# A change to a kernel

A Trainium2 kernel in raw Bass. Each change is traced through the code before it is run; then its result is given, and at the end why.

## The inputs

From the reference program:

~~~python
kernel_name = 'mk_conv_preact_d2_conv_nchw32_r4_d6d470'
~~~

The reference program's inputs, by name, type and shape:

~~~text
x: float32 [8, 32, 64, 64]
L0_conv_W_ih_f: float32 [64, 32]
L0_conv_W_hh_f: float32 [64, 16]
L0_conv_b_ih_f: float32 [64]
L0_conv_b_hh_f: float32 [64]
L0_conv_W_ih_b: float32 [64, 32]
L0_conv_W_hh_b: float32 [64, 16]
L0_conv_b_ih_b: float32 [64]
L0_conv_b_hh_b: float32 [64]
L0_conv_W_lin: float32 [32, 32]
L0_conv_b_lin: float32 [32]
L1_conv_conv_w: float32 [32, 32, 3, 3]
L1_conv_conv_b: float32 [32]
L1_conv_offx_dw_w: float32 [32, 1, 3, 3]
L1_conv_offx_dw_b: float32 [32]
L1_conv_offx_bn_g: float32 [32]
L1_conv_offx_bn_b: float32 [32]
L1_conv_offx_pw_w: float32 [9, 32, 1, 1]
L1_conv_offx_pw_b: float32 [9]
L1_conv_offy_dw_w: float32 [32, 1, 3, 3]
L1_conv_offy_dw_b: float32 [32]
L1_conv_offy_bn_g: float32 [32]
L1_conv_offy_bn_b: float32 [32]
L1_conv_offy_pw_w: float32 [9, 32, 1, 1]
L1_conv_offy_pw_b: float32 [9]
L1_conv_dscx_w: float32 [32, 32, 9]
L1_conv_dscy_w: float32 [32, 32, 9]
L1_conv_fus_w: float32 [32, 96, 1, 1]
L1_conv_fus_bn_g: float32 [32]
L1_conv_fus_bn_b: float32 [32]
~~~

## The kernel

This version passes the check below. Parts that the changes do not touch are left out, as marked.

~~~python
import concourse.bass as bass
from concourse import mybir
from contextlib import ExitStack
F32 = mybir.dt.float32
BF16 = mybir.dt.bfloat16
P = 128
Q = 4
C = 32
S = 64
PIX = S * S
L = 2 * PIX
HID = 16
K = 9
SEQ = 2 * S
DQ = Q * HID
GROUP = 4
NG = S // GROUP
ROWS = 8
CH = ROWS * S
NCH = L // CH
PAD = S + 2
PARTS = 3
ONE_ROW = 3 * C + PARTS * K
NROW = ONE_ROW + 2
HROWS = ROWS // 2
SL = HROWS * S
NSEL = Q * 4 + 2
GN_EPS = 1e-5
BN_EPS = 1e-5
GN1, GN2, BN, BNF = range(4)
(V_BLIN, V_CONVB, V_FG, V_FB, V_G1, V_G2) = range(6)
V_DWB, V_BNG, V_BNB, V_PWB = 6, 8, 10, 12
NVEC = 14
def build(nc, x, wx, whh, wlin, gate_bias, gate_ind, cw, fus, dsc, dwd, pw, dm, vec, avg, sel, pos, out):
    ACT = mybir.ActivationFunctionType
    ALU = mybir.AluOpType
    AX = mybir.AxisListType
    ds = bass.ds
    ctx = ExitStack()
    with ctx:
        def sb(name, shape, dt=F32):
            return ctx.enter_context(nc.sbuf_tensor(name, shape, dt))
        def sem(name):
            return ctx.enter_context(nc.semaphore(name))
        xs = sb("xs", [P, L])
        img = sb("img", [P, 2 * PAD * PAD])
# ... lines 47 to 50 left out
        vecs = sb("vecs", [P, NVEC])
        avgs = sb("avgs", [P, 3, P])
# ... lines 53 to 55 left out
        stats = sb("stats", [P, NCH, 6])
        small = sb("small", [P, 41])
        mv = small[:, 0:4].rearrange("p (n a) -> p n a", a=2)
        nt = small[:, 4:20].rearrange("p (a n) -> p a n", n=2)
        coef = small[:, 20:40].rearrange("p (i a n) -> p i a n", a=2, n=2)
        cbias = small[:, 40:41]
        psum = ctx.enter_context(nc.psum_tensor("psum", [P, 8 * CH], F32))
        ps = [psum[:, i * CH:(i + 1) * CH] for i in range(8)]
        xv = xs[:, :].rearrange("p (b f t) -> p b f t", b=2, f=S)
        xg = img[:, 0:L].rearrange("p (b f t) -> p b f t", b=2, f=S)
        pad = img[:, :].rearrange("p (b h w) -> p b h w", b=2, h=PAD)
        acc = seq[:, 0:L]
# ... lines 68 to 70 left out
        def region(n):
            nonlocal o
            o += n
            return wide[:, o - n:o]
# ... lines 75 to 93 left out
        h_x = wide[:, 0:L]
        h_y = wide[:, L:2 * L]
        hxv = h_x.rearrange("p (b h w) -> p b h w", b=2, h=S)
        hyt = h_y.rearrange("p (b w h) -> p b w h", b=2, w=S)
        def hy_chunk(n, rows=slice(0, P)):
            r0 = n % (NCH // 2) * ROWS
            return hyt[rows, n // (NCH // 2), :, r0:r0 + ROWS]
# ... lines 101 to 116 left out
        stats_hy = of[:, L // 2 + 2 * K * C:L // 2 + 2 * K * C + NCH * 6].rearrange("p (n s) -> p n s", s=6)
# ... lines 118 to 120 left out
        mean_in = sem("mean_in"); mean_out = sem("mean_out"); dev_in = sem("dev_in")
        var_out = sem("var_out"); sqrt_in = sem("sqrt_in"); sqrt_out = sem("sqrt_out")
        norm_done = sem("norm_done"); link = sem("link")
        xg_ready = sem("xg_ready"); x1_act = sem("x1_act"); gb_ready = sem("gb_ready"); gb_zero = sem("gb_zero"); halved = sem("halved")
        gates_ready = [sem(f"gates_ready{b}") for b in range(2)]
        sig_ready = [sem(f"sig_ready{b}") for b in range(2)]
        prod_ready = [sem(f"prod_ready{b}") for b in range(2)]
        c_ready = [sem(f"c_ready{b}") for b in range(2)]
        tc_ready = [sem(f"tc_ready{b}") for b in range(2)]
        h_ready = [sem(f"h_ready{b}") for b in range(2)]
        xst_ready = sem("xst_ready"); x_used = sem("x_used")
        hf_stored = sem("hf_stored"); h_stored = sem("h_stored"); h_last = sem("h_last")
        pool_turn = sem("pool_turn")
        lin_ready = sem("lin_ready"); x1_ready = sem("x1_ready")
        fuse_mm = sem("fuse_mm"); zeroed = sem("zeroed"); fuse_ev = sem("fuse_ev"); pool_chain = sem("pool_chain")
        pad_zero = sem("pad_zero"); pad_ready = [sem(f"pad_ready{b}") for b in range(2)]
        conv_mm = sem("conv_mm"); conv_ev = sem("conv_ev"); hx_mm = sem("hx_mm"); hx_ev = sem("hx_ev")
        hy_mm = sem("hy_mm"); hy_ev = sem("hy_ev")
        relu_x = sem("relu_x"); relu_y = sem("relu_y")
        off_mm, part1, rest1, part2, rest2, part3 = ([sem(f"{n}{a}") for a in "xy"]
                                                     for n in ("off_mm", "part1", "rest1", "part2", "rest2", "part3"))
        y8_zero = sem("y8_zero"); y8_half = sem("y8_half"); y8_read = sem("y8_read"); v8_ready = sem("v8_ready")
        xc_ready = sem("xc_ready"); oc_ready = sem("oc_ready"); d_ready = sem("d_ready"); d_read = sem("d_read"); v_ready = sem("v_ready")
        y_ready = sem("y_ready"); y_read = sem("y_read"); y8_ready = sem("y8_ready")
        out_ready = sem("out_ready"); out_read = sem("out_read"); fin_relu = sem("fin_relu"); fin_ready = sem("fin_ready")
        def pad_rows(b, row, dy, dx, n):
            return pad[:, b, ds(row + dy, n), dx:dx + S]
        def stream_gates(b, j):
            c0 = (4 * (j // GROUP) + 2 * b) * CH
            return psum[:, c0:c0 + 2 * CH].rearrange("p (g f t) -> p g f t", g=4, f=GROUP)[:, :, j % GROUP]
        UNROLL = 2 * GROUP
        HATS = 9
        def hat_tile(par, i):
            return v8[:, par, :, :] if i == 8 else vt[:, par, i // 2, 2 * (i % 2):2 * (i % 2) + 2, :]
        USES, Y8_USE = 10, 0
        def use_bank(par, u):
            return ps[(0, 2, 1)[u % 3] if par == 0 else (2, 0, 1)[u % 3]]
        def use_free(par, u):
            return (-2, 0, -1)[u] if u < 3 else u - 2
        def hat_use(i):
            return i if i < Y8_USE else i + 1
        Y_BANK, O_BANK = (3, 4, 5, 6), 7
        PAIRS = 5
        NORM_BANK = 7
        PLACES = {0: 0, 2: 1, 1: 2}
        TURN = (0, 2, 1)
        CONV_ROUNDS, made = [], [0, 0, 0]
        for m in range(3 * NCH // 4):
            kinds = (0, 2, 1, TURN[m % 3])
            CONV_ROUNDS.append([])
            for j in kinds:
                CONV_ROUNDS[m].append((j, made[j]))
                made[j] += 1
        X_PLACE = {n: i for jobs in CONV_ROUNDS for i, (j, n) in enumerate(jobs) if j == 1}
        def conv_bank(m, i):
            return ps[4 * (m % 2) + i]
        ROUNDS = 4
        RC = NCH // ROUNDS
        FUSED_AT = K * C
        BY_ACT = tuple(range(1, NCH, 3))
        def by_act(n):
            return sum(1 for m in BY_ACT if m <= n)
        def by_dve(n):
            return n + 1 - by_act(n)
        block = ctx.enter_context(nc.Block())
        def load_x(queue, n, qs):
            b, rows = n // 2, slice((n % 2) * S // 2, (n % 2 + 1) * S // 2)
            for q in qs:
                queue.dma_start(xv[C * q:C * q + C, b, rows], x[2 * q + b, :, rows, :]).then_inc(x_in[n], 16)
        def store_out(queue, c, qs, landed):
            b, h0 = c // 4, 16 * (c % 4)
            for q in qs:
                queue.dma_start(out[2 * q + b, :, h0:h0 + 16, :],
                                fin.rearrange("p (b h w) -> p b h w", b=2, h=S)[C * q:C * q + C, b, h0:h0 + 16]
                                ).then_inc(landed, 16)
        @block.sync
        def _(sp):
            for n in range(4):
                load_x(sp, n, (0, 1))
            sp.dma_start(wx_s, wx).then_inc(lstm_in, 16)
            sp.dma_start(whh_s, whh).then_inc(lstm_in, 16)
            sp.dma_start(wlin_s, wlin).then_inc(lstm_in, 16)
            sp.wait_ge(lin_ready, NCH)
            sp.dma_start(dmask, dm.bitcast(BF16)).then_inc(dmask_in, 16)
            sp.wait_ge(conv_ev, NCH)
            sp.wait_ge(norm_done, BN + 1)
            for a in range(2):
                sp.dma_start(ob[a][ONE_ROW + 1:ONE_ROW + 2, :], pos.bitcast(BF16)).then_inc(pos_in, 16)
            for c in range(8):
                sp.wait_ge(fin_ready, c + 1)
                store_out(sp, c, (0, 1), stored)
            sp.wait_ge(stored, 16 * 8 * 2)
        @block.gpsimd
        def _(pool):
            chain = [0]
            def step(ins):
                chain[0] += 1
                ins.then_inc(pool_chain, 1)
                pool.wait_ge(pool_chain, chain[0])
# ... lines 220 to 224 left out
            nc.gpsimd.nop().then_inc(h_stored, 2)
            def stage_x(rows, rows_b, par):
                nc.gpsimd.tensor_copy(xst[:, par, 0].rearrange("p f (b t) -> p f b t", b=2),
                                      xg[:, :, rows, :].rearrange("p b f t -> p f b t"))
                nc.gpsimd.tensor_copy(xst[:, par, 1, ::-1].rearrange("p f (b t) -> p f b t", b=2),
                                      xg[:, :, rows_b, :].rearrange("p b f t -> p f b t")).then_inc(xst_ready, 1)
            def store_h(rows, rows_b, par, count, stores, staged):
                for b in range(2):
                    pool.wait_ge(h_ready[b], count)
                pool.wait_ge(xst_ready, staged)
                pool.sem_inc(pool_turn, 1)
                tile = hst[:, par * GROUP:(par + 1) * GROUP]
                nc.gpsimd.tensor_copy(hall[0:DQ, rows].rearrange("p f b t -> p f (b t)"), tile[0:DQ]).then_inc(hf_stored, 1)
                pool.wait_ge(hf_stored, stores)
                pool.sem_inc(pool_turn, 1)
                nc.gpsimd.tensor_copy(hall[DQ:P, rows_b].rearrange("p f b t -> p f (b t)"), tile[DQ:P, ::-1]
                                      ).then_inc(h_stored, 1)
            def halve(w, by):
                return nc.gpsimd.tensor_scalar(w, w, by, 1.0, ALU.mult, ALU.mult)
# ... lines 244 to 263 left out
            pool.wait_ge(x_used, NG)
            nc.gpsimd.memset(pad[:, :, 0:PAD:PAD - 1, :], 0.0).then_inc(pad_zero, 1)
            nc.gpsimd.memset(pad[:, :, 1:1 + S, 0:PAD:PAD - 1], 0.0).then_inc(pad_zero, 1)
            for a in range(2):
                pool.wait_ge(off_mm[a], 2 * ROUNDS)
            def last_hat(par):
                nc.gpsimd.tensor_scalar(v8[:, par], v8[:, par], 1.0, 1.0, ALU.min, ALU.subtract).then_inc(v8_ready, 1)
            def chunk(a, b, r, g, fresh):
                for par in range(2):
# ... lines 273 to 278 left out
                    if not fresh:
                        pool.wait_ge(d_read, r * (2 * USES) + (2 * USES * g + USES * par - USES))
                    nc.gpsimd.tensor_copy(xc[:, par, :].rearrange("p (r n) -> p r n", r=HROWS), src).then_inc(xc_ready, 1)
                    if not fresh:
                        last_hat(par)
# ... lines 284 to 304 left out
        def _(act):
            for n in range(4):
                load_x(act, n, (2, 3))
            act.dma_start(vecs[:, :], vec).then_inc(misc_in, 16)
            act.dma_start(avgs[:, :, :], avg).then_inc(misc_in, 16)
            act.dma_start(gb_f, gate_bias).then_inc(lstm_in, 16)
            act.wait_ge(gb_zero, 1)
            act.dma_start(gi_b[0:12, :], gate_ind.bitcast(BF16)).then_inc(lstm_in, 16)
            def norm_sqrt(i, n):
                act.wait_ge(sqrt_in, i + 1)
                nc.scalar.activation(nt[:, 3, 0:n], nt[:, 2, 0:n], ACT.Sqrt).then_inc(sqrt_out, 1)
            norm_sqrt(GN1, 2)
            act.wait_ge(norm_done, GN1 + 1)
            nc.scalar.activation(xg[:, 1], xv[:, 1], ACT.Identity, bias=coef[:, GN1, 1, 1:2],
                                 scale=coef[:, GN1, 0, 1:2]).then_inc(xg_ready, 1)
            act.dma_start(dsc_s, dsc).then_inc(conv_in, 16)
            act.dma_start(f23_s[:, 0:3, :], fus[1]).then_inc(conv_in, 16)
            act.dma_start(cw_s, cw).then_inc(conv_in, 16)
            act.dma_start(fus_s, fus[0]).then_inc(conv_in, 16)
            act.dma_start(pws[:, :, :], pw).then_inc(conv_in, 16)
            act.dma_start(dwd_s, dwd).then_inc(conv_in, 16)
            act.dma_start(sels[:, :, :], sel.bitcast(BF16)).then_inc(conv_in, 16)
            def gate_functions(b, j, count):
                act.wait_ge(gates_ready[b], count)
                nc.scalar.activation(cells[:, b, 0:4, :], stream_gates(b, j), ACT.Tanh).then_inc(sig_ready[b], 1)
            def cell_tanh(b, count):
                act.wait_ge(c_ready[b], count)
                nc.scalar.activation(tc_[:, b], cells[:, b, 4, :], ACT.Tanh, scale=0.5).then_inc(tc_ready[b], 1)
            def act_step(j, count):
                for b in range(2):
                    gate_functions(b, j, count)
                    cell_tanh(b, count)
            for st in range(S):
                act_step(st % UNROLL, st + 1)
            for n in BY_ACT:
                act.wait_ge(lin_ready, n + 1)
                nc.scalar.activation(xv[:, :, 4 * n:4 * n + 4, :].rearrange("p b f t -> p f b t"),
                                     ps[4 + n % 3][:, :].rearrange("p (f b t) -> p f b t", f=4, b=2), ACT.Identity,
                                     bias=vecs[:, V_BLIN:V_BLIN + 1]).then_inc(x1_act, 1)
            for a in range(2):
                act.wait_ge(fuse_mm, a + 1)
                nc.scalar.activation(wc[:, a, :], ps[a][:, 0:K * C], ACT.Copy, scale=-1.0).then_inc(fuse_ev, 1)
            for n in range(3):
                m = min(4, K - 4 * n) * P
                at = FUSED_AT if n == 2 else 0
                last = nc.scalar.activation(of[:, K * P + 4 * P * n:K * P + 4 * P * n + m], ps[(2, 3, 0)[n]][:, at:at + m], ACT.Copy)
            nc.scalar.activation(cbias, ps[1][:, K * C:K * C + 1], ACT.Copy).then_inc(fuse_ev, 1)
            norm_sqrt(GN2, 2)
            act.wait_ge(norm_done, GN2 + 1)
            act.wait_ge(pad_zero, 2)
            nc.scalar.activation(pad[:, 1, 1:1 + S, 1:1 + S], xv[:, 1], ACT.Identity, bias=coef[:, GN2, 1, 1:2],
                                 scale=coef[:, GN2, 0, 1:2]).then_inc(pad_ready[1], 1)
            for m, jobs in enumerate(CONV_ROUNDS):
                for i, (j, n) in enumerate(jobs):
                    if j == 1:
                        continue
                    made_by, done = (conv_mm, conv_ev) if j == 0 else (hy_mm, hy_ev)
                    bias = cbias if j == 0 else vecs[:, V_DWB + 1:V_DWB + 2]
                    def evacuate(own, at):
                        src = conv_bank(m, i)[at, :]
                        if j == 2:
                            to, src = hy_chunk(n, own), src.rearrange("p (h w) -> p w h", h=ROWS)
                        else:
                            to = acc[own, n * CH:(n + 1) * CH]
                        return nc.scalar.activation(to, src, ACT.Identity, bias=bias[at, 0:1])
                    act.wait_ge(made_by, n + 1)
                    if i == PLACES[j]:
                        last = evacuate(slice(0, P), slice(0, P))
                    else:
                        for q in range(Q):
                            at, own = C * ((q + i) % Q), C * ((q + PLACES[j]) % Q)
                            last = evacuate(slice(own, own + C), slice(at, at + C))
                    last.then_inc(done, 1)
            norm_sqrt(BN, 2)
            def relu_y_round(rd):
                v = h_y[:, rd * RC * CH:(rd + 1) * RC * CH]
                nc.scalar.activation(v, v, ACT.Relu, bias=coef[:, BN, 1, 1:2], scale=coef[:, BN, 0, 1:2]
                                     ).then_inc(relu_y, 1)
            def parts_x(rd):
                for ready, done in ((off_mm[0], part1[0]), (rest1[0], part2[0]), (rest2[0], part3[0])):
                    for n in range(2):
                        act.wait_ge(ready, 2 * rd + n + 1)
                        nc.scalar.activation(ob[0][0:ONE_ROW + 1, (RC * rd + 2 * n) * CH:(RC * rd + 2 * n + 2) * CH],
                                             psum[0:ONE_ROW + 1, 2 * n * CH:(2 * n + 2) * CH], ACT.Identity,
                                             bias=vecs[0:ONE_ROW + 1, V_PWB:V_PWB + 1]).then_inc(done, 1)
                    if done is part1[0] and rd + 1 < ROUNDS:
                        relu_y_round(rd + 1)
            act.wait_ge(norm_done, BN + 1)
            relu_y_round(0)
            for rd in range(ROUNDS):
                parts_x(rd)
            act.wait_ge(y8_zero, 1)
            with act.Fori(0, 2 * NCH) as g:
                for par in range(2):
                    act.wait_ge(y8_ready, g * 2 + (par + 1))
                    nc.scalar.activation(y8[0:S, par, :, 0:Q:2, :], use_bank(par, Y8_USE)[0:S, 0:2 * HROWS * C].rearrange(
                        "p (r q m) -> p r q m", r=HROWS, q=2), ACT.Copy).then_inc(d_read, 1)
                    for i in range(HATS):
                        act.wait_ge(d_ready, g * (2 * HATS) + (par * HATS + i + 1))
                        nc.scalar.activation(hat_tile(par, i), use_bank(par, hat_use(i)).rearrange("p (q n) -> p q n", q=2),
                                             ACT.Abs).then_inc(d_read, 1)
            norm_sqrt(BNF, 1)
            act.wait_ge(norm_done, BNF + 1)
            for c in range(8):
                v = ds(c * (L // 8), L // 8)
                nc.scalar.activation(fin[:, v], acc[:, v], ACT.Relu, bias=coef[:, BNF, 1, 0:1],
                                     scale=coef[:, BNF, 0, 0:1]).then_inc(fin_relu, 1)
        @block.vector
        def _(dve):
            chain = [0]
            def step(ins):
                chain[0] += 1
                ins.then_inc(link, 1)
                dve.wait_ge(link, chain[0])
            def norm(i, n, eps, gamma, beta):
# ... lines 420 to 423 left out
                gm, gv = ps[NORM_BANK][:, 0:n], ps[NORM_BANK][:, 8:8 + n]
                v.tensor_copy(t[0], m).then_inc(mean_in, 1)
                dve.wait_ge(mean_out, i + 1)
                step(v.tensor_copy(t[6], gm))
                step(v.tensor_tensor(t[1], m, t[6], ALU.subtract))
                step(v.tensor_tensor(t[1], t[1], t[1], ALU.mult))
                v.tensor_tensor(t[1], t[1], var, ALU.add).then_inc(dev_in, 1)
                dve.wait_ge(var_out, i + 1)
                v.tensor_scalar(t[2], gv, float(eps), None, ALU.add).then_inc(sqrt_in, 1)
                dve.wait_ge(sqrt_out, i + 1)
                step(v.reciprocal(t[4], t[3]))
# ... lines 435 to 446 left out
                dve.wait_ge(norm_done, i + 1)
            def stats_of(src, b, lo=0, hi=NCH // 2):
                for r in range(lo, hi):
                    n = b * (NCH // 2) + r
                    last = nc.vector.bn_stats(stats[:, n, :], src(b, r))
                return last
            def aggregate(n):
                for j in range(n):
                    k = NCH // n
                    last = nc.vector.bn_aggr(mv[:, j, :], stats[:, j * k:(j + 1) * k, :])
                step(last)
# ... lines 458 to 465 left out
            nc.vector.tensor_scalar(xg[:, 0], xv[:, 0], coef[:, GN1, 0, 0:1], coef[:, GN1, 1, 0:1],
                                    ALU.mult, ALU.add).then_inc(xg_ready, 1)
            dve.wait_ge(lstm_in, 16 * 5)
            dve.wait_ge(gb_zero, 1)
# ... lines 470 to 473 left out
            nc.vector.scalar_tensor_tensor(gb_b[0:12, :], gb_2, vecs[0:12, V_G2:V_G2 + 1], gb_r,
                                           ALU.mult, ALU.add).then_inc(gb_ready, 1)
            dve.wait_ge(xg_ready, 2)
            nc.vector.tensor_copy(xst[:, 0, 0].rearrange("p f (b t) -> p f b t", b=2),
# ... lines 478 to 483 left out
            def cell(b, count):
                dve.wait_ge(sig_ready[b], count)
                nc.vector.scalar_tensor_tensor(prod[:, b].rearrange("p (g n) -> p g n", g=2), cells[:, b, 1:3, :], 1.0,
                                               cells[:, b, 0:5:4, :], ALU.add, ALU.mult).then_inc(prod_ready[b], 1)
                dve.wait_ge(prod_ready[b], count)
                nc.vector.scalar_tensor_tensor(cells[:, b, 4, :], prod[:, b, S:2 * S], 0.5, prod[:, b, 0:S],
                                               ALU.mult, ALU.add).then_inc(c_ready[b], 1)
            def hidden(b, j, count, group=None):
                if group is not None:
                    dve.wait_ge(h_stored, group)
                dve.wait_ge(tc_ready[b], count)
                nc.vector.scalar_tensor_tensor(hst[:, j, b * S:(b + 1) * S], cells[:, b, 3, :], 1.0, tc_[:, b],
                                               ALU.add, ALU.mult).then_inc(h_ready[b], 1)
            def dve_step(j, count, group):
                for b in range(2):
                    cell(b, count)
                    hidden(b, j, count, group if b == 0 and j % GROUP == 0 else None)
# ... lines 501 to 509 left out
            def stats_x1(c):
                dve.wait_ge(x1_ready, 2 * by_dve(2 * c + 1))
                dve.wait_ge(x1_act, by_act(2 * c + 1))
                for b in range(2):
                    last = nc.vector.bn_stats(stats[:, b * (NCH // 2) + c, :], flat(xs)(b, c))
                return last
            for n in range(NCH):
                if n not in BY_ACT:
                    dve.wait_ge(lin_ready, n + 1)
                    for b in range(2):
                        xr = xv[:, b, 4 * n:4 * n + 4, :]
                        nc.vector.scalar_tensor_tensor(
                            xr, ps[4 + n % 3][:, :].rearrange("p (f b t) -> p b f t", f=4, b=2)[:, b],
                            vecs[:, V_BLIN:V_BLIN + 1], xr, ALU.add, ALU.add).then_inc(x1_ready, 1)
                if n % 2 == 0 and n > 0:
                    stats_x1(n // 2 - 1)
            step(stats_x1(NCH // 2 - 1))
            aggregate(2)
            norm(GN2, 2, GN_EPS, None, None)
            dve.wait_ge(pad_zero, 2)
            nc.vector.tensor_scalar(pad[:, 0, 1:1 + S, 1:1 + S], xv[:, 0], coef[:, GN2, 0, 0:1],
                                    coef[:, GN2, 1, 0:1], ALU.mult, ALU.add).then_inc(pad_ready[0], 1)
            for m, jobs in enumerate(CONV_ROUNDS):
                for i, (j, n) in enumerate(jobs):
                    if j == 1:
                        v = h_x[:, n * CH:(n + 1) * CH]
                        dve.wait_ge(hx_mm, n + 1)
                        nc.vector.tensor_scalar(v, conv_bank(m, i)[:, :], vecs[:, V_DWB:V_DWB + 1], None, ALU.add
                                                ).then_inc(hx_ev, 1)
                for j, n in jobs:
                    if j == 2:
                        dve.wait_ge(hy_ev, n + 1)
                        last = nc.vector.bn_stats(stats_hy[:, n, :], hy_chunk(n))
                for j, n in jobs:
                    if j == 1:
                        dve.wait_ge(hx_ev, n + 1)
                        last = nc.vector.bn_stats(stats[:, n, :], h_x[:, n * CH:(n + 1) * CH])
            step(last)
            nc.vector.bn_aggr(mv[:, 0, :], stats[:, :, :])
            step(nc.vector.bn_aggr(mv[:, 1, :], stats_hy))
            norm(BN, 2, BN_EPS, vecs[:, V_BNG:V_BNG + 2], vecs[:, V_BNB:V_BNB + 2])
            def relu_round(rd):
                v = h_x[:, rd * RC * CH:(rd + 1) * RC * CH]
                step(nc.vector.tensor_scalar(v, v, coef[:, BN, 0, 0:1], coef[:, BN, 1, 0:1], ALU.mult, ALU.add))
                nc.vector.tensor_scalar(v, v, 0.0, None, ALU.max).then_inc(relu_x, 1)
            def parts_y(rd):
                for ready, done in ((off_mm[1], part1[1]), (rest1[1], part2[1]), (rest2[1], part3[1])):
                    for n in range(2):
                        dve.wait_ge(ready, 2 * rd + n + 1)
                        nc.vector.tensor_scalar(ob[1][0:ONE_ROW + 1, (RC * rd + 2 * n) * CH:(RC * rd + 2 * n + 2) * CH],
                                                psum[0:ONE_ROW + 1, (RC + 2 * n) * CH:(RC + 2 * n + 2) * CH],
                                                vecs[0:ONE_ROW + 1, V_PWB + 1:V_PWB + 2], None, ALU.add).then_inc(done, 1)
                    if done is part1[1] and rd + 1 < ROUNDS:
                        relu_round(rd + 1)
# ... lines 564 to 566 left out
            nc.vector.nop().then_inc(out_read, 2)
            def hats(r, g, par, between=None):
                for k in range(PAIRS - 1):
                    if k == 0:
# ... lines 571 to 580 left out
            def evac_y(r, g, par, q):
                dve.wait_ge(y_ready, r * (2 * Q) + (g * 2 * Q + par * Q + q + 2))
                nc.vector.tensor_copy(yt[:, par, q:q + 2], psum[:, Y_BANK[q] * CH:(Y_BANK[q] + 2) * CH].rearrange(
                    "p (q r m) -> p q r m", q=2, r=HROWS)).then_inc(y_read, 1)
            def gather(a, b, r, par, count, before=None):
                dve.wait_ge(out_ready, count)
                if before is not None:
                    dve.wait_ge(out_read, count + 1)
                r4, o = ds(r * ROWS + HROWS * par, HROWS), ps[O_BANK][:, 0:SL]
                v = accv[:, b, r4, :] if a == 0 else accv[:, b, :, r4]
                o = o.rearrange("p (r n) -> p r n" if a == 0 else "p (r n) -> p n r", r=HROWS)
                nc.vector.tensor_tensor(v, o, v, ALU.add).then_inc(out_read, 1)
                if before is not None:
                    column_stats(*before)
            def column_stats(b, r):
                return nc.vector.bn_stats(stats_y[:, ds(r + b * (NCH // 2), 1), :].rearrange("p o s -> p (o s)"),
                                          accv[:, b, :, ds(r * ROWS, ROWS)])
# ... lines 598 to 602 left out
                    def chunk(r, rprev, ahead):
                        if ahead:
                            before = (a, b, rprev, 1, r * 2 + 2 * g0)
                        elif g0:
                            last = (g0 // 8 - 1) % 2
                            before = ((g0 // 8 - 1) // 2, last, 7, 1, 2 * g0)
                        else:
                            before = None
                        hats(r, g0, 0, before)
                        hats(r, g0, 1, (a, b, r, 0, r * 2 + (2 * g0 + 1),
                                        None if a == 0 else (b, rprev) if ahead else (0, 7) if b == 1 else None))
# ... lines 614 to 616 left out
            gather(1, 1, 7, 1, 2 * 2 * NCH)
            dve.wait_ge(out_read, 2 + 2 * 2 * NCH)
            step(column_stats(1, 7))
            step(nc.vector.bn_aggr(mv[:, 0, :], stats_y))
            norm(BNF, 1, BN_EPS, vecs[:, V_FG:V_FG + 1], vecs[:, V_FB:V_FB + 1])
            for c in range(8):
                v = ds(c * (L // 8), L // 8)
                dve.wait_ge(fin_relu, c + 1)
                nc.vector.tensor_tensor(fin[:, v], fin[:, v], xs[:, v], ALU.add).then_inc(fin_ready, 1)
        @block.tensor
        def _(pe):
            mm = nc.tensor.matmul
            def norm_mm(i, n):
                m = avgs[:, 0 if i <= GN2 else 1, :]
                pe.wait_ge(mean_in, i + 1)
                mm(ps[NORM_BANK][:, 0:n], m, nt[:, 0, 0:n], start=True, stop=True).then_inc(mean_out, 1)
                pe.wait_ge(dev_in, i + 1)
                mm(ps[NORM_BANK][:, 8:8 + n], m, nt[:, 1, 0:n], start=True, stop=True).then_inc(var_out, 1)
            pe.wait_ge(misc_in, 32)
            norm_mm(GN1, 2)
            def gates_x(b, g, par, group):
                bank = ps[4 * par + 2 * b + g // 2]
                if b == 0 and g == 0:
                    pe.wait_ge(xst_ready, group)
                if g % 2 == 0:
                    for d in range(2):
                        mm(bank[DQ * d:DQ * d + DQ, :], gb_b[:, DQ * d:DQ * d + DQ],
                           gi_b[:, g * GROUP * S:(g + 2) * GROUP * S], start=True, stop=False)
                for d in range(2):
                    last = mm(bank[DQ * d:DQ * d + DQ, (g % 2) * GROUP * S:(g % 2 + 1) * GROUP * S], wx_s[:, d, g, :],
                              xst[:, par, d, :, b * S:(b + 1) * S], start=False, stop=(g % 2 == 1))
                if b == 1 and g == 3:
                    last.then_inc(x_used, 1)
            def gates_h(b, j, count):
                pe.wait_ge(h_ready[b], count)
                gates = stream_gates(b, j)
                for g in range(4):
                    for d in range(2):
                        half = slice(DQ * d, DQ * d + DQ)
                        last = mm(gates[half, g], whh_s[:, g, half],
                                  hst[:, (j - 1) % UNROLL, b * S:(b + 1) * S], start=False, stop=True,
                                  skip_group_check=True)
                last.then_inc(gates_ready[b], 1)
# ... lines 660 to 665 left out
            def pe_step(j, count, group):
                for b in range(2):
                    gates_h(b, j, count)
                    if group is not None:
                        gates_x(b, j % GROUP, 1 - j // GROUP, group)
# ... lines 671 to 675 left out
            FUSED = (2, 3, 0)
            def fuse(t):
                at = FUSED_AT if t == K - 1 else (t % 4) * P
                mm(ps[FUSED[t // 4]][:, at:at + P], cw_s[:, t, :], fus_s, start=(t % 4 == 0 and t < K - 1), stop=(t % 4 == 3))
                if t == K - 1:
                    mm(ps[1][:, K * C:K * C + 1], fus_s, vecs[:, V_CONVB:V_CONVB + 1], start=False, stop=False)
                for a in range(2):
                    last = mm(ps[a][:, t * C:(t + 1) * C], dsc_s[:, a, t, :], f23_s[:, a, :], start=(t == 0), stop=(t == K - 1))
                    if t == K - 1:
                        last.then_inc(fuse_mm, 1)
# ... lines 686 to 700 left out
            for n in range(NCH):
                if n >= 3:
                    pe.wait_ge(x1_ready, 2 * by_dve(n - 3))
                    pe.wait_ge(x1_act, by_act(n - 3))
                last = mm(ps[4 + n % 3], wlin_s, seq[:, n * 4 * SEQ:(n + 1) * 4 * SEQ], start=True, stop=n not in BY_ACT)
                if n in BY_ACT:
                    last = mm(ps[4 + n % 3], avgs[:, 2, :], xv[:, :, 4 * n:4 * n + 4, :].rearrange("p b f t -> p f b t"),
                              start=False, stop=True)
                last.then_inc(lin_ready, 1)
            norm_mm(GN2, 2)
            pe.wait_ge(fuse_ev, 3)
            for b in range(2):
                pe.wait_ge(pad_ready[b], 1)
            read = [0, 0, 0]
            for m, jobs in enumerate(CONV_ROUNDS):
                if m >= 2:
                    for j, n in CONV_ROUNDS[m - 2]:
                        read[j] = n + 1
                    pe.wait_ge(conv_ev, read[0])
                    pe.wait_ge(hx_ev, read[1])
                    pe.wait_ge(hy_ev, read[2])
                for t in range(K):
                    for i, (j, n) in enumerate(jobs):
                        b, r0 = n // (NCH // 2), n % (NCH // 2) * ROWS
                        for q in range(Q):
                            rows, to = slice(C * q, C * q + C), (q + i) % Q
                            w = cwf[rows, t, rows] if j == 0 else dwd_s[rows, j - 1, t, :]
                            last = mm(conv_bank(m, i)[C * to:C * to + C, :], w,
                                      pad[rows, b, r0 + t // 3:r0 + t // 3 + ROWS, t % 3:t % 3 + S],
                                      start=(t == 0), stop=(t == K - 1))
                        if t == K - 1:
                            last.then_inc((conv_mm, hx_mm, hy_mm)[j], 1)
            norm_mm(BN, 2)
            pe.wait_ge(conv_ev, NCH)
            pe.wait_ge(dmask_in, 16)
            for rd in range(ROUNDS):
                b, n0 = rd // 2, rd % 2 * RC
                pe.wait_ge(relu_x, rd + 1)
                pe.wait_ge(relu_y, rd + 1)
                for n in range(RC):
                    if rd > 0 and n % 2 == 0:
                        for a in range(2):
                            pe.wait_ge(part3[a], 2 * rd - 2 + n // 2 + 1)
                    r0 = slice((n0 + n) * ROWS, (n0 + n + 1) * ROWS)
                    for a in range(2):
                        for q in range(Q):
                            at = (q + (X_PLACE[b * NCH // 2 + n0 + n] if a == 0 else PLACES[2])) % Q
                            rows = slice(C * at, C * at + C)
                            rhs = (hxv if a == 0 else hyt)[rows, b, r0, :]
                            last = mm(ps[RC * a + n][C * q:C * q + C, :], pws[rows, a, :], rhs, start=True, stop=True)
                        if n % 2 == 1:
                            last.then_inc(off_mm[a], 1)
                for m, (ready, done) in enumerate(((part1, rest1), (part2, rest2))):
                    for n in range(RC):
                        for a in range(2):
                            if n % 2 == 0:
                                pe.wait_ge(ready[a], 2 * rd + n // 2 + 1)
                            last = mm(ps[RC * a + n][0:ONE_ROW + 1, :], dmask[:, m, :],
                                      ob[a][0:ONE_ROW + 1, (RC * rd + n) * CH:(RC * rd + n + 1) * CH],
                                      start=False, stop=True, skip_group_check=True)
                            if n % 2 == 1:
                                last.then_inc(done[a], 1)
            COLUMN_TILES = [slice(C * j, C * j + C) for j in range(4)]
            def free_bank(s, slots, par, u):
                if not (isinstance(s, int) and (s + slots) * USES + use_free(par, u) <= 0):
                    pe.wait_ge(d_read, s * USES + (slots * USES + use_free(par, u)))
            def dist(s, slots, par, i):
                free_bank(s, slots, par, hat_use(i))
                if hat_use(i) == Y8_USE + 3:
                    pe.wait_ge(y8_read, s + (slots + 1))
                bank = use_bank(par, hat_use(i))
                for e in range(2):
                    k = 4 * Q + e if i == 8 else 4 * (2 * (i % 2) + e) + i // 2
                    for c in COLUMN_TILES:
                        last = mm(bank[c, e * SL:(e + 1) * SL], sels[:, k, c], oc[0:NROW, par, :],
                                  start=(e == 0), stop=(e == 1))
                last.then_inc(d_ready, 1)
            def project(s, slots, par):
# ... lines 779 to 782 left out
                def ninth(tiles, r8):
                    for q, e in tiles:
                        c, at = slice(C * q, C * q + C), (2 * r8 + q // 2) * C
                        last = mm(use_bank(par, Y8_USE)[S * e:S * e + S, at:at + C], xc[c, par, r8 * S:(r8 + 1) * S],
                                  wcv[c, 0, 8, :], start=(r8 == 0 and tiles == first), stop=True, skip_group_check=True)
                    if r8 == HROWS - 1:
                        last.then_inc(y8_half if tiles == first else y8_ready, 1)
                def eight(tiles, r):
                    for q, e in tiles:
                        c = slice(C * q, C * q + C)
                        last = mm(ps[Y_BANK[q]][S * e:S * e + S, r * P:(r + 1) * P], xc[c, par, r * S:(r + 1) * S],
                                  wcv[c, 0, e:8:2, :], start=(r == 0), stop=(r == HROWS - 1))
                        done[q] += 1
                        if done[q] == 2 * HROWS:
                            last.then_inc(y_ready, 1)
# ... lines 798 to 816 left out
            GROUPS = HROWS * 5
            GROUPS_AFTER = (0, 2, 2, 3, 2, 3, 2, 3, 3, 0)
# ... lines 819 to 837 left out
            def copies(s, slots):
                pe.wait_ge(xc_ready, s + (slots + 1))
                pe.wait_ge(oc_ready, s + (slots + 1))
            def uses(s, slots, par, us, ahead):
                for u in us:
                    if u == USES - 1 and ahead:
                        copies(s, slots + 2)
                    if u != Y8_USE:
                        dist(s, slots + 1, 1 - par, u - 1)
                    g0 = sum(GROUPS_AFTER[:u])
                    for group in range(g0, g0 + GROUPS_AFTER[u]):
                        product(s, slots, par, group)
            SPLIT = 4
            def head(s, slots, par):
                project(s, slots + 1, 1 - par)
                uses(s, slots, par, range(SPLIT), True)
            def tail(s, slots, par, ahead=True):
                uses(s, slots, par, range(SPLIT, USES), ahead)
            pe.wait_ge(pos_in, 32)
# ... lines 857 to 874 left out
def layout(inputs):
# ... lines 876 to 913 left out
    vec = np.zeros((P, NVEC), f)
    for a, n in enumerate("xy"):
        w = g[f"L1_conv_dsc{n}_w"]
        pww, pwb = g[f"L1_conv_off{n}_pw_w"][:, :, 0, 0], g[f"L1_conv_off{n}_pw_b"]
        for q in range(Q):
            s = slice(q * 32, (q + 1) * 32)
            for k in range(K):
                dsc[:, a, k, s] = w[:, :, k]
            for p in range(PARTS):
                r = C * q + p * K
                pw[s, a, p * K:p * K + K] = pww.T
                vec[r:r + K, V_PWB + a] = pwb
            vec[s, V_DWB + a] = g[f"L1_conv_off{n}_dw_b"]
            vec[s, V_BNG + a] = g[f"L1_conv_off{n}_bn_g"]
            vec[s, V_BNB + a] = g[f"L1_conv_off{n}_bn_b"]
            for k in range(K):
                dwd[s, a, k][np.arange(C), np.arange(C)] = g[f"L1_conv_off{n}_dw_w"].reshape(C, 9)[:, k]
        vec[ONE_ROW, V_PWB + a] = 1
    for q in range(Q):
        s = slice(q * 32, (q + 1) * 32)
        vec[s, V_BLIN] = g["L0_conv_b_lin"]
        vec[s, V_CONVB] = g["L1_conv_conv_b"]
        vec[s, V_FG] = g["L1_conv_fus_bn_g"]
        vec[s, V_FB] = g["L1_conv_fus_bn_b"]
    vec[4:12, V_G1] = -1
    vec[8:12, V_G2] = -1
    ch = np.arange(P)
# ... lines 941 to 957 left out
    pos = np.tile(np.arange(S), L // S)[None].astype(f)
# ... lines 959 to 961 left out
def kernel(**inputs):
# ... lines 963 to 968 left out
    for name, a in layout(inputs).items():
        a = _np.ascontiguousarray(a)
        arrays[f"in_{name}_dram"] = a
        args[name] = nc.dram_tensor(f"in_{name}_dram", a.shape, _mybir.dt.from_np(a.dtype), kind="ExternalInput").ap()
    args["fus"] = (args["fus"], args.pop("f23"))
    out = nc.dram_tensor("out_0_dram", (2 * Q, C, S, S), _mybir.dt.float32, kind="ExternalOutput").ap()
# ... lines 975 to 978 left out
~~~

## The check

Each version is built for the chip and then run in the instruction-level simulator with its race detector on. The run must end, and the outputs must be finite and agree with the reference within bounds. A version can fail by a data race, a semaphore race, a deadlock, NaN or inf, wrong values, a read of memory that it has not written, or a refusal by the build. The simulator fills memory that was never written with NaN and refuses most reads of bytes that still belong to an earlier tile.

## Change 1, to the kernel above

~~~diff
--- before.py
+++ after.py
@@ -30,7 +30,8 @@
 GN1, GN2, BN, BNF = range(4)
 (V_BLIN, V_CONVB, V_FG, V_FB, V_G1, V_G2) = range(6)
 V_DWB, V_BNG, V_BNB, V_PWB = 6, 8, 10, 12
-NVEC = 14
+V_DWW = 14
+NVEC = V_DWW + 2 * K
 def build(nc, x, wx, whh, wlin, gate_bias, gate_ind, cw, fus, dsc, dwd, pw, dm, vec, avg, sel, pos, out):
     ACT = mybir.ActivationFunctionType
     ALU = mybir.AluOpType
@@ -135,7 +136,7 @@
         fuse_mm = sem("fuse_mm"); zeroed = sem("zeroed"); fuse_ev = sem("fuse_ev"); pool_chain = sem("pool_chain")
         pad_zero = sem("pad_zero"); pad_ready = [sem(f"pad_ready{b}") for b in range(2)]
         conv_mm = sem("conv_mm"); conv_ev = sem("conv_ev"); hx_mm = sem("hx_mm"); hx_ev = sem("hx_ev")
-        hy_mm = sem("hy_mm"); hy_ev = sem("hy_ev")
+        hy_mm = sem("hy_mm"); hy_ev = sem("hy_ev"); dw_first = sem("dw_first")
         relu_x = sem("relu_x"); relu_y = sem("relu_y")
         off_mm, part1, rest1, part2, rest2, part3 = ([sem(f"{n}{a}") for a in "xy"]
                                                      for n in ("off_mm", "part1", "rest1", "part2", "rest2", "part3"))
@@ -162,18 +163,33 @@
         Y_BANK, O_BANK = (3, 4, 5, 6), 7
         PAIRS = 5
         NORM_BANK = 7
-        PLACES = {0: 0, 2: 1, 1: 2}
-        TURN = (0, 2, 1)
-        CONV_ROUNDS, made = [], [0, 0, 0]
-        for m in range(3 * NCH // 4):
-            kinds = (0, 2, 1, TURN[m % 3])
-            CONV_ROUNDS.append([])
-            for j in kinds:
-                CONV_ROUNDS[m].append((j, made[j]))
-                made[j] += 1
-        X_PLACE = {n: i for jobs in CONV_ROUNDS for i, (j, n) in enumerate(jobs) if j == 1}
-        def conv_bank(m, i):
-            return ps[4 * (m % 2) + i]
+        ON_DVE = ((2, 0), (2, 4), (1, 0))
+        DW_CHUNKS = 4
+        def conv_rounds():
+            conv, hy = iter(range(NCH)), iter(range(NCH // 2, NCH))
+            hx = iter(range(DW_CHUNKS, NCH))
+            rounds = []
+            for m in range(8):
+                rounds.append([(0, 0, next(conv)), (1, 2, next(hy)),
+                               (2, 0, next(conv)) if m % 2 else (2, 1, next(hx)), (3, 1, next(hx))])
+            rounds.append([(i, 0, next(conv)) for i in (0, 2, 1, 3)])
+            return rounds
+        CONV_ROUNDS = conv_rounds()
+        CONV_ONLY = len(CONV_ROUNDS) - 1
+        JOB_NO, X_PLACE, Y_PLACE = {}, {n: 0 for n in range(DW_CHUNKS)}, (0, 1)
+        for jobs in CONV_ROUNDS:
+            for i, j, n in jobs:
+                JOB_NO[j, n] = sum(1 for key in JOB_NO if key[0] == j) + 1
+                if j == 1:
+                    X_PLACE[n] = i
+        def conv_bank(m, k):
+            return ps[4 * (m % 2) + k]
+        def dw_block(j, n):
+            r0, rows = n * ROWS, DW_CHUNKS * ROWS
+            def src(t):
+                v = pad[:, 0, r0 + t // 3:r0 + t // 3 + rows, t % 3:t % 3 + S]
+                return v if j == 1 else v.rearrange("p h w -> p w h")
+            return src, hxv[:, 0, r0:r0 + rows, :] if j == 1 else hyt[:, 0, :, r0:r0 + rows]
         ROUNDS = 4
         RC = NCH // ROUNDS
         FUSED_AT = K * C
@@ -354,28 +370,34 @@
             act.wait_ge(pad_zero, 2)
             nc.scalar.activation(pad[:, 1, 1:1 + S, 1:1 + S], xv[:, 1], ACT.Identity, bias=coef[:, GN2, 1, 1:2],
                                  scale=coef[:, GN2, 0, 1:2]).then_inc(pad_ready[1], 1)
-            for m, jobs in enumerate(CONV_ROUNDS):
-                for i, (j, n) in enumerate(jobs):
-                    if j == 1:
-                        continue
-                    made_by, done = (conv_mm, conv_ev) if j == 0 else (hy_mm, hy_ev)
-                    bias = cbias if j == 0 else vecs[:, V_DWB + 1:V_DWB + 2]
-                    def evacuate(own, at):
-                        src = conv_bank(m, i)[at, :]
-                        if j == 2:
-                            to, src = hy_chunk(n, own), src.rearrange("p (h w) -> p w h", h=ROWS)
-                        else:
-                            to = acc[own, n * CH:(n + 1) * CH]
-                        return nc.scalar.activation(to, src, ACT.Identity, bias=bias[at, 0:1])
-                    act.wait_ge(made_by, n + 1)
-                    if i == PLACES[j]:
-                        last = evacuate(slice(0, P), slice(0, P))
+            act.wait_ge(pad_ready[0], 1)
+            for j, n in ON_DVE[1:]:
+                src, to = dw_block(j, n)
+                nc.scalar.activation(to, src(0), ACT.Identity, bias=vecs[:, V_DWB + j - 1:V_DWB + j],
+                                     scale=vecs[:, V_DWW + (j - 1) * K:V_DWW + (j - 1) * K + 1]).then_inc(dw_first, 1)
+            def evacuate(m, k):
+                i, j, n = CONV_ROUNDS[m][k]
+                made_by, done = ((conv_mm, conv_ev), (hx_mm, hx_ev), (hy_mm, hy_ev))[j]
+                bias = cbias if j == 0 else vecs[:, V_DWB + j - 1:V_DWB + j]
+                act.wait_ge(made_by, JOB_NO[j, n])
+                turns = 0 if j else i
+                for own, at in {0: ((slice(0, P), slice(0, P)),),
+                                2: ((slice(0, S), slice(S, P)), (slice(S, P), slice(0, S)))}.get(
+                                    turns, [(slice(C * q, C * q + C), slice(C * ((q + turns) % Q), C * ((q + turns) % Q) + C))
+                                            for q in range(Q)]):
+                    src = conv_bank(m, k)[at, :]
+                    if j == 2:
+                        to, src = hy_chunk(n, own), src.rearrange("p (h w) -> p w h", h=ROWS)
                     else:
-                        for q in range(Q):
-                            at, own = C * ((q + i) % Q), C * ((q + PLACES[j]) % Q)
-                            last = evacuate(slice(own, own + C), slice(at, at + C))
-                    last.then_inc(done, 1)
+                        to = (acc, h_x)[j][own, n * CH:(n + 1) * CH]
+                    last = nc.scalar.activation(to, src, ACT.Identity, bias=bias[at, 0:1])
+                last.then_inc(done, 1)
+            for m in range(CONV_ONLY):
+                for k in range(4):
+                    evacuate(m, k)
             norm_sqrt(BN, 2)
+            for k in range(2):
+                evacuate(CONV_ONLY, k)
             def relu_y_round(rd):
                 v = h_y[:, rd * RC * CH:(rd + 1) * RC * CH]
                 nc.scalar.activation(v, v, ACT.Relu, bias=coef[:, BN, 1, 1:2], scale=coef[:, BN, 0, 1:2]
@@ -387,10 +409,13 @@
                         nc.scalar.activation(ob[0][0:ONE_ROW + 1, (RC * rd + 2 * n) * CH:(RC * rd + 2 * n + 2) * CH],
                                              psum[0:ONE_ROW + 1, 2 * n * CH:(2 * n + 2) * CH], ACT.Identity,
                                              bias=vecs[0:ONE_ROW + 1, V_PWB:V_PWB + 1]).then_inc(done, 1)
+                        if rd == 0 and done is part1[0] and n == 0:
+                            evacuate(CONV_ONLY, 3)
                     if done is part1[0] and rd + 1 < ROUNDS:
                         relu_y_round(rd + 1)
             act.wait_ge(norm_done, BN + 1)
             relu_y_round(0)
+            evacuate(CONV_ONLY, 2)
             for rd in range(ROUNDS):
                 parts_x(rd)
             act.wait_ge(y8_zero, 1)
@@ -529,21 +554,30 @@
             dve.wait_ge(pad_zero, 2)
             nc.vector.tensor_scalar(pad[:, 0, 1:1 + S, 1:1 + S], xv[:, 0], coef[:, GN2, 0, 0:1],
                                     coef[:, GN2, 1, 0:1], ALU.mult, ALU.add).then_inc(pad_ready[0], 1)
-            for m, jobs in enumerate(CONV_ROUNDS):
-                for i, (j, n) in enumerate(jobs):
-                    if j == 1:
-                        v = h_x[:, n * CH:(n + 1) * CH]
-                        dve.wait_ge(hx_mm, n + 1)
-                        nc.vector.tensor_scalar(v, conv_bank(m, i)[:, :], vecs[:, V_DWB:V_DWB + 1], None, ALU.add
-                                                ).then_inc(hx_ev, 1)
-                for j, n in jobs:
-                    if j == 2:
-                        dve.wait_ge(hy_ev, n + 1)
-                        last = nc.vector.bn_stats(stats_hy[:, n, :], hy_chunk(n))
-                for j, n in jobs:
-                    if j == 1:
-                        dve.wait_ge(hx_ev, n + 1)
-                        last = nc.vector.bn_stats(stats[:, n, :], h_x[:, n * CH:(n + 1) * CH])
+            def dw_stats(j, n):
+                if j == 1:
+                    return nc.vector.bn_stats(stats[:, n, :], h_x[:, n * CH:(n + 1) * CH])
+                return nc.vector.bn_stats(stats_hy[:, n, :], hy_chunk(n))
+            def round_stats(m):
+                for i, j, n in CONV_ROUNDS[m]:
+                    if j:
+                        dve.wait_ge((hx_ev, hy_ev)[j - 1], JOB_NO[j, n])
+                        last = dw_stats(j, n)
+                return last
+            for k, (j, n) in enumerate(ON_DVE):
+                src, to = dw_block(j, n)
+                weight = lambda t: vecs[:, V_DWW + (j - 1) * K + t:V_DWW + (j - 1) * K + t + 1]
+                if k == 0:
+                    dve.wait_ge(pad_ready[0], 1)
+                    step(nc.vector.tensor_scalar(to, src(0), weight(0), vecs[:, V_DWB + j - 1:V_DWB + j], ALU.mult, ALU.add))
+                else:
+                    dve.wait_ge(dw_first, k)
+                for t in range(1, K):
+                    step(nc.vector.scalar_tensor_tensor(to, src(t), weight(t), to, ALU.mult, ALU.add))
+                for c in range(DW_CHUNKS):
+                    dw_stats(j, n + c)
+                for m in ((0, 1), (2, 3, 4), (5, 6, 7))[k]:
+                    last = round_stats(m)
             step(last)
             nc.vector.bn_aggr(mv[:, 0, :], stats[:, :, :])
             step(nc.vector.bn_aggr(mv[:, 1, :], stats_hy))
@@ -626,12 +660,17 @@
         @block.tensor
         def _(pe):
             mm = nc.tensor.matmul
+            def norm_mean(i, n):
+                pe.wait_ge(mean_in, i + 1)
+                mm(ps[NORM_BANK][:, 0:n], avgs[:, 0 if i <= GN2 else 1, :], nt[:, 0, 0:n], start=True, stop=True
+                   ).then_inc(mean_out, 1)
+            def norm_var(i, n):
+                pe.wait_ge(dev_in, i + 1)
+                mm(ps[NORM_BANK][:, 8:8 + n], avgs[:, 0 if i <= GN2 else 1, :], nt[:, 1, 0:n], start=True, stop=True
+                   ).then_inc(var_out, 1)
             def norm_mm(i, n):
-                m = avgs[:, 0 if i <= GN2 else 1, :]
-                pe.wait_ge(mean_in, i + 1)
-                mm(ps[NORM_BANK][:, 0:n], m, nt[:, 0, 0:n], start=True, stop=True).then_inc(mean_out, 1)
-                pe.wait_ge(dev_in, i + 1)
-                mm(ps[NORM_BANK][:, 8:8 + n], m, nt[:, 1, 0:n], start=True, stop=True).then_inc(var_out, 1)
+                norm_mean(i, n)
+                norm_var(i, n)
             pe.wait_ge(misc_in, 32)
             norm_mm(GN1, 2)
             def gates_x(b, g, par, group):
@@ -714,24 +753,25 @@
             read = [0, 0, 0]
             for m, jobs in enumerate(CONV_ROUNDS):
                 if m >= 2:
-                    for j, n in CONV_ROUNDS[m - 2]:
-                        read[j] = n + 1
+                    for i, j, n in CONV_ROUNDS[m - 2]:
+                        read[j] = JOB_NO[j, n]
                     pe.wait_ge(conv_ev, read[0])
                     pe.wait_ge(hx_ev, read[1])
                     pe.wait_ge(hy_ev, read[2])
                 for t in range(K):
-                    for i, (j, n) in enumerate(jobs):
+                    if m == CONV_ONLY and t == K - 2:
+                        norm_mean(BN, 2)
+                    for k, (i, j, n) in enumerate(jobs):
                         b, r0 = n // (NCH // 2), n % (NCH // 2) * ROWS
                         for q in range(Q):
                             rows, to = slice(C * q, C * q + C), (q + i) % Q
                             w = cwf[rows, t, rows] if j == 0 else dwd_s[rows, j - 1, t, :]
-                            last = mm(conv_bank(m, i)[C * to:C * to + C, :], w,
+                            last = mm(conv_bank(m, k)[C * to:C * to + C, :], w,
                                       pad[rows, b, r0 + t // 3:r0 + t // 3 + ROWS, t % 3:t % 3 + S],
                                       start=(t == 0), stop=(t == K - 1))
                         if t == K - 1:
                             last.then_inc((conv_mm, hx_mm, hy_mm)[j], 1)
-            norm_mm(BN, 2)
-            pe.wait_ge(conv_ev, NCH)
+            norm_var(BN, 2)
             pe.wait_ge(dmask_in, 16)
             for rd in range(ROUNDS):
                 b, n0 = rd // 2, rd % 2 * RC
@@ -741,10 +781,12 @@
                     if rd > 0 and n % 2 == 0:
                         for a in range(2):
                             pe.wait_ge(part3[a], 2 * rd - 2 + n // 2 + 1)
+                    if rd == 0 and n != 1:
+                        pe.wait_ge(conv_ev, NCH - 2 + max(n - 1, 0))
                     r0 = slice((n0 + n) * ROWS, (n0 + n + 1) * ROWS)
                     for a in range(2):
                         for q in range(Q):
-                            at = (q + (X_PLACE[b * NCH // 2 + n0 + n] if a == 0 else PLACES[2])) % Q
+                            at = (q + (X_PLACE[b * NCH // 2 + n0 + n] if a == 0 else Y_PLACE[b])) % Q
                             rows = slice(C * at, C * at + C)
                             rhs = (hxv if a == 0 else hyt)[rows, b, r0, :]
                             last = mm(ps[RC * a + n][C * q:C * q + C, :], pws[rows, a, :], rhs, start=True, stop=True)
@@ -924,6 +966,7 @@
                 pw[s, a, p * K:p * K + K] = pww.T
                 vec[r:r + K, V_PWB + a] = pwb
             vec[s, V_DWB + a] = g[f"L1_conv_off{n}_dw_b"]
+            vec[s, V_DWW + a * K:V_DWW + (a + 1) * K] = g[f"L1_conv_off{n}_dw_w"].reshape(C, 9)
             vec[s, V_BNG + a] = g[f"L1_conv_off{n}_bn_g"]
             vec[s, V_BNB + a] = g[f"L1_conv_off{n}_bn_b"]
             for k in range(K):
~~~

### Trace

1. Hunks in order.
 - `NVEC` goes from 14 to 32, so `vecs` and `vec` widen by 18 columns.
 - New semaphore `dw_first`.
 - `CONV_ROUNDS` is rebuilt as triples (place, kind, chunk), with `JOB_NO`, `X_PLACE`, `Y_PLACE`, `ON_DVE` and `dw_block`.
 - ACT: two first-tap passes into `h_y`/`h_x`, then all evacuations, with the last round split around the BN norm and `parts_x`.
 - DVE: depthwise taps for three blocks, then stats.
 - PE: `norm_mm` is split, the mean is moved into round 8, bank index `k` is separated from place `i`, and the `conv_ev` waits are spread over rd 0.
 - Host: weights go into `vec[s, V_DWW...]`.

2. Do the rounds cover every chunk? `NCH` is 16. Rounds 0..7 give 8 conv plus 4 more in odd rounds, 12 in all; round 8 gives 12..15. hy gets 8..15 (eight `next`). hx gets 8 plus 4 in even rounds, so 4..15. `ON_DVE` supplies hy 0..3, hy 4..7 and hx 0..3. All are covered once. `JOB_NO` is n+1 for conv, n-3 for hx, n-7 for hy, in PE issue order.

3. Are places read back correctly? PE writes row group q to quadrant (q+i)%4. For j=0, turns 2 copies 64:128 to 0:64 and the reverse; turns 1 or 3 goes quadrant by quadrant with `at=(q+turns)%Q`. For j=1 and 2 turns is 0, so the data stays rotated. hy always uses i=1 for batch half 1, and `Y_PLACE[1]` is 1; the DVE blocks lie in half 0 with place 0. hx chunk 4 has place 2, chunks 5 and 6 place 3, chunk 0 place 0, each from `X_PLACE`. The bias columns repeat per quadrant in the host code. Agreement holds.

4. Block geometry. For (2,4), r0=32 and rows=32, so t=8 reads pad rows 34:66, and `PAD` is 66. The hy source is rearranged to [P,64,32], as is `hyt[:,0,:,32:64]`. hx 0 is `hxv[:,0,0:32]`, chunks 0..3 of `h_x`. Weights sit at `V_DWW+(j-1)*K+t`, filled by the host with a (32,9) block. All operands are fp32 SBUF with [P,1] scalars, legal for VectorE and ScalarE.

5. Who orders the taps? ACT follows its `pad_zero` wait with `act.wait_ge(pad_ready[0], 1)`, then increments `dw_first` twice. DVE at k=1 waits 1, at k=2 waits 2. At k=0 DVE writes its own tap 0 under `step`. Each accumulating tap reads `to` and is also under `step`, which answers the Trainium skill's page VectorE: DVE Perf Modes, where a same-engine read after write needs a semaphore. ACT writes columns 32:64 of each `hyt` row while DVE writes 0:32, so bytes are disjoint.

6. Do the earlier writes into `wide` meet live data? They now happen just after GN2 instead of after a conv matmul. DVE has passed `var_out` of GN2, which PE issues after the fuse and linear matmuls. The Trainium skill's page PSUM says MATMULs complete in program order. ACT has passed `norm_done`. Between that point and round 0 PE waits only on `fuse_ev` and `pad_ready`. Conv operands `cwf` and `dwd_s` had to coexist with `h_y` already, since PE read them while ACT wrote hy. The layout of `wide` is partly left out, but no printed reader of dead data remains.

7. Bank reuse, m=2: `read` is conv 1, hx 2, hy 1, matching all four jobs of round 0. For m=3: conv 3, hx 3, hy 2, matching round 1. For m=8: round 6's counts are conv 10, hx 11, hy 7. Banks 0..3 are then free. Last-round groups write only those banks.

8. Is bank 7 free at t=7 of round 8, when `norm_mean(BN, 2)` writes it? Its previous owner is round 7 k=3, hx chunk 15, job 12. DVE waits `hx_ev` 12 in `round_stats(7)` before the norm raises `mean_in`, so that evacuation is over. The start flag clears bank 7 only, not the open groups in 0..3. DVE reads bank 7 while PE finishes banks 0..3: different banks. `norm_var` waits `dev_in`, after the mean copy.

9. Cycle check. DVE needs round 7 evacuated; ACT does that before `norm_sqrt(BN)`. ACT then waits for `sqrt_in`, needing `var_out`, which PE reaches without any round 8 evacuation. ACT then evacuates k=0 and 1 (`conv_ev` 14), waits `norm_done`, runs relu y 0, and evacuates k=2 (15). PE at rd 0, n=0 needs 14; n=1 needs nothing more and raises `off_mm` to 1. ACT's first part reads banks 0,1, then k=3 gives 16, which PE needs for n=3. n=2 needs 15. No cycle.

10. Can off matmuls overwrite live banks? n=0 writes banks 0 and 4, n=1 banks 1 and 5: `conv_ev` 14 covers 0 and 1. n=2 writes bank 2 after 15, n=3 bank 3 after 16. Banks 4..7 belonged to round 7: conv jobs 11 and 12 are under 14, hy and hx are behind `mean_in`, and the norm values in bank 7 are behind `relu_x`. While ACT reads bank 3, PE stops short of it.

11. The removed `pe.wait_ge(conv_ev, NCH)` also protected `acc`. It now occurs as 16 before the second `off_mm` increment, ahead of later uses through PE. SP still waits 16 and `norm_done` before the pos rows. If `ob` shares `img` (definition left out), its first writes follow `off_mm`, after every conv matmul, and all DVE/ACT taps precede `norm_done`.

12. Stats. hx rows 0..3 and 4..15, hy 0..7 and 8..15 are all written before `bn_aggr`; `step(last)` waits on the latest one of an in-order engine. Every partition still holds 16 chunks, and the averaging over the four groups of a channel is indifferent to rotation. The new `h_x` writer is ACT; DVE has seen `hx_ev` 12 before its relu. `relu_y` on ACT follows `norm_done`, after DVE's `h_y` writes.

13. Space grows by 72 bytes per partition and one semaphore; the total cannot be formed because declarations are left out.

14. No fault survives. The riskiest new access is the mean matmul into bank 7 inside round 8, closed by the `(hx_ev, hy_ev)[j - 1]` wait in `round_stats`; next is the late evacuation of bank 3, closed by the `conv_ev` wait of 16 at n=3. The forecast is a pass, with residual risk in the unseen overlay of `wide` and `of`.

Verdict before the run: it passes the check (chance of passing: 86 in 100).

### Result

The version passed the check. It also gave the right result on a Trainium2 chip.

## Why change 1 passed

A near version failed with a data race:

~~~text
RaceCondition: Single-core race (core 0)
READ(img) without proper synchronization with prior op WRITE(img) which is DVE instruction #479, but this READ is only synchronized with DVE instructions through #478.
[cut]
~~~

From that version to this one:

~~~diff
--- before.py
+++ after.py
@@ -569,4 +569,5 @@
                 weight = lambda t: vecs[:, V_DWW + (j - 1) * K + t:V_DWW + (j - 1) * K + t + 1]
                 if k == 0:
+                    dve.wait_ge(pad_ready[0], 1)
                     step(nc.vector.tensor_scalar(to, src(0), weight(0), vecs[:, V_DWB + j - 1:V_DWB + j], ALU.mult, ALU.add))
                 else:
~~~

The place most easily broken is DVE reading its own fresh output. The `nc.vector.tensor_scalar` into `pad[:, 0, 1:1 + S, 1:1 + S]` is followed directly by the new first tap, whose `src(0)` is a view of the same `pad`, hence of `img`. Before the change DVE had no printed read of `pad` here.

The write carries `.then_inc(pad_ready[0], 1)`, and `dve.wait_ge(pad_ready[0], 1)` in the `k == 0` branch makes DVE wait for its completion. The near version differs by that line alone. Its message says a READ of `img` was ordered with DVE only through #478, while the write was #479. The pair is likely that affine write and the first `tensor_scalar` tap.

The rule comes from the message and from the Trainium skill's VectorE: DVE Perf Modes page: queue order, and the DRAIN between operations, do not make a same-engine read after write safe; a semaphore does.

The other accesses are closed by printed lines. ACT waits on `pad_ready[0]` and its own queue's `pad_zero`. The borders are behind `dve.wait_ge(pad_zero, 2)`, each DVE tap is under `step`, and `dw_first` hands over the two ACT first taps. Bank 7 is free through `hx_ev` 12, and banks 0 to 3 through `conv_ev` 14, 15 and 16.

The trace in hindsight. The outcome was right, but the deciding wait was never named. Step 5 came nearest: it closed the chain on `to` with `step` and quoted ACT's `act.wait_ge(pad_ready[0], 1)`, yet did not ask who orders DVE's own read of `pad` after DVE's write. Step 14 ranked bank 7 and bank 3 as the risks instead. The recount agrees: jobs conv 10, hx 11, hy 7 through round 6; hx job 12 in bank 7; `conv_ev` 14, 15, 16; 18 new columns, 72 bytes. Step 6 and the `ob` remark in step 11 rested on left-out layout; the pass settles those doubts for the simulator, and the separate chip run gave the right result.

To carry over. When a change makes VectorE read a buffer that its own preceding instruction writes, look for a wait on that write's semaphore between them, even if the semaphore was meant for other engines; queue order does not close the read.
